# Two chained graph-attention layers over 32 graphs in hand-synchronised Bass: software-pipelined turns, shared PSUM job banks, split float32r products

A Trainium2 kernel in raw Bass, reviewed for correctness before it was run.

## The reference

~~~python
import numpy as np
import jax
import jax.numpy as jnp
def _softmax(x, axis=-1):
    return jax.nn.softmax(x, axis=axis)
def _gelu(x):
    return jax.nn.gelu(x, approximate=True)
def _silu(x):
    return jax.nn.silu(x)
def _sigmoid(x):
    return jax.nn.sigmoid(x)
def _layernorm(x, axis=-1, eps=1e-05):
    m = jnp.mean(x, axis=axis, keepdims=True)
    v = jnp.var(x, axis=axis, keepdims=True)
    return (x - m) / jnp.sqrt(v + eps)
def _scatter_add(tgt, idx, src, axis=0):
    return tgt.at[idx].add(src)
def _segment_sum(src, seg, n):
    return jax.ops.segment_sum(src, seg, n)
kernel_name = 'mk_adj_preln_d2_adj_r2_a4334b'
def setup_inputs(seed: int=0):
    np.random.seed(seed)
    _w = jnp.asarray
    def _rec_inputs():
        import jax
        import jax.numpy as jnp
        _gk = jax.random.key(seed)
        x = -0.0005207 + 1.001 * jax.random.normal(jax.random.fold_in(_gk, 1), (32, 256, 256), jnp.float32)
        _a = jax.random.bernoulli(jax.random.fold_in(_gk, 2), 0.0078125, (32, 256, 256))
        _a = jnp.logical_or(_a, jnp.swapaxes(_a, -1, -2))
        _a = jnp.logical_or(_a, jnp.eye(256, dtype=bool))
        adj = _a
        return (x, adj)
    x, adj = _rec_inputs()
    def _L0_gnn_setup():
        import jax, jax.numpy as jnp
        import numpy as np
        EMB = 256
        HEADS = 8
        HEAD_DIM = 64
        INNER = HEADS * HEAD_DIM
        B, S = (2, 1024)
        SCALE = HEAD_DIM ** (-0.5)
        MIN_SCORE = -1000000000.0
        LN_EPS = 1e-05
        key = jax.random.key(seed)
        ks = jax.random.split(key, 6)
        x = jax.random.normal(ks[0], (B, S, EMB), dtype=jnp.float32)
        graph_mask = jax.random.uniform(ks[1], (B, S, S)) < 0.05
        gamma = jnp.ones((EMB,), jnp.float32)
        beta = jnp.zeros((EMB,), jnp.float32)
        w_qkv = jax.random.normal(ks[2], (3 * INNER, EMB), jnp.float32) * EMB ** (-0.5)
        w_out = jax.random.normal(ks[3], (EMB, INNER), jnp.float32) * INNER ** (-0.5)
        b_out = jnp.zeros((EMB,), jnp.float32)
        return {'x': x, 'graph_mask': graph_mask, 'gamma': gamma, 'beta': beta, 'w_qkv': w_qkv, 'w_out': w_out, 'b_out': b_out}
    _L0_gnn_all = _L0_gnn_setup()
    _L0_gnn_in = {k: v for k, v in _L0_gnn_all.items() if k in ('gamma', 'beta', 'w_qkv', 'w_out', 'b_out')}
    del _L0_gnn_all
    def _L1_gnn_setup():
        import jax, jax.numpy as jnp
        import numpy as np
        QUERY_DIM = 256
        HEADS = 4
        DIM_HEAD = 64
        INNER = HEADS * DIM_HEAD
        B, N = (4, 1024)
        key = jax.random.key(seed)
        ks = jax.random.split(key, 6)
        s = 1.0 / np.sqrt(QUERY_DIM)
        x = jax.random.normal(ks[0], (B, N, QUERY_DIM), dtype=jnp.float32)
        adjacency_mask = jax.random.randint(ks[1], (B, N, N), 0, 2) > 0
        Wq = jax.random.normal(ks[2], (QUERY_DIM, INNER), dtype=jnp.float32) * s
        Wk = jax.random.normal(ks[3], (QUERY_DIM, INNER), dtype=jnp.float32) * s
        Wv = jax.random.normal(ks[4], (QUERY_DIM, INNER), dtype=jnp.float32) * s
        Wo = jax.random.normal(ks[5], (INNER, QUERY_DIM), dtype=jnp.float32) * (1.0 / np.sqrt(INNER))
        bo = jnp.zeros((QUERY_DIM,), dtype=jnp.float32)
        return {'x': x, 'adjacency_mask': adjacency_mask, 'Wq': Wq, 'Wk': Wk, 'Wv': Wv, 'Wo': Wo, 'bo': bo}
    _L1_gnn_all = _L1_gnn_setup()
    _L1_gnn_in = {k: v for k, v in _L1_gnn_all.items() if k in ('Wq', 'Wk', 'Wv', 'Wo', 'bo')}
    del _L1_gnn_all
    return {'x': x, 'adj': adj, 'L0_gnn_gamma': _L0_gnn_in['gamma'], 'L0_gnn_beta': _L0_gnn_in['beta'], 'L0_gnn_w_qkv': _L0_gnn_in['w_qkv'], 'L0_gnn_w_out': _L0_gnn_in['w_out'], 'L0_gnn_b_out': _L0_gnn_in['b_out'], 'L1_gnn_Wq': _L1_gnn_in['Wq'], 'L1_gnn_Wk': _L1_gnn_in['Wk'], 'L1_gnn_Wv': _L1_gnn_in['Wv'], 'L1_gnn_Wo': _L1_gnn_in['Wo'], 'L1_gnn_bo': _L1_gnn_in['bo']}
def reference(x, adj, L0_gnn_gamma, L0_gnn_beta, L0_gnn_w_qkv, L0_gnn_w_out, L0_gnn_b_out, L1_gnn_Wq, L1_gnn_Wk, L1_gnn_Wv, L1_gnn_Wo, L1_gnn_bo):
    import jax
    import jax.numpy as jnp
    def _L0_gnn_ref(x, graph_mask, gamma, beta, w_qkv, w_out, b_out):
        import jax, jax.numpy as jnp
        import numpy as np
        EMB = 256
        HEADS = 8
        HEAD_DIM = 64
        INNER = HEADS * HEAD_DIM
        B, S = (2, 1024)
        SCALE = HEAD_DIM ** (-0.5)
        MIN_SCORE = -1000000000.0
        LN_EPS = 1e-05
        bsz, seq_len, _ = x.shape
        mu = jnp.mean(x, axis=-1, keepdims=True)
        var = jnp.mean(jnp.square(x - mu), axis=-1, keepdims=True)
        h = (x - mu) * jax.lax.rsqrt(var + LN_EPS) * gamma + beta
        qkv = h @ w_qkv.T
        q, k, v = jnp.split(qkv, 3, axis=-1)
        q = q.reshape(bsz, seq_len, HEADS, HEAD_DIM)
        k = k.reshape(bsz, seq_len, HEADS, HEAD_DIM)
        v = v.reshape(bsz, seq_len, HEADS, HEAD_DIM)
        scores = jnp.einsum('bihd,bjhd->bhij', q, k) * SCALE
        eye = jnp.eye(seq_len, dtype=bool)[None]
        mask = graph_mask | eye
        scores = jnp.where(mask[:, None], scores, MIN_SCORE)
        probs = jax.nn.softmax(scores, axis=-1)
        out = jnp.einsum('bhij,bjhd->bihd', probs, v)
        out = out.reshape(bsz, seq_len, INNER)
        return out @ w_out.T + b_out
    def _L1_gnn_ref(x, adjacency_mask, Wq, Wk, Wv, Wo, bo):
        import jax, jax.numpy as jnp
        import numpy as np
        QUERY_DIM = 256
        HEADS = 4
        DIM_HEAD = 64
        INNER = HEADS * DIM_HEAD
        B, N = (4, 1024)
        scale = DIM_HEAD ** (-0.5)
        def split_heads(t):
            b, n, _ = t.shape
            return t.reshape(b, n, HEADS, DIM_HEAD).transpose(0, 2, 1, 3)
        q = split_heads(x @ Wq)
        k = split_heads(x @ Wk)
        v = split_heads(x @ Wv)
        sim = jnp.einsum('bhid,bhjd->bhij', q, k) * scale
        neg = -jnp.finfo(sim.dtype).max
        sim = jnp.where(adjacency_mask[:, None, :, :], sim, neg)
        attn = jax.nn.softmax(sim, axis=-1)
        out = jnp.einsum('bhij,bhjd->bhid', attn, v)
        out = out.transpose(0, 2, 1, 3).reshape(x.shape[0], x.shape[1], INNER)
        return out @ Wo + bo
    h = jnp.maximum(_layernorm(x, axis=-1), 0.0)
    x = x + _L0_gnn_ref(h, adj, L0_gnn_gamma, L0_gnn_beta, L0_gnn_w_qkv, L0_gnn_w_out, L0_gnn_b_out)
    h = jnp.maximum(_layernorm(x, axis=-1), 0.0)
    x = x + _L1_gnn_ref(h, adj, L1_gnn_Wq, L1_gnn_Wk, L1_gnn_Wv, L1_gnn_Wo, L1_gnn_bo)
    return x
_drawn_inputs = setup_inputs
def setup_inputs(seed=0):
    import zlib
    import numpy as np
    out = dict(_drawn_inputs(seed))
    spreads = {'L0_gnn_gamma': (1.0, 0.2),
     'L0_gnn_beta': (0.0, 0.1),
     'L0_gnn_b_out': (0.0, 0.1),
     'L1_gnn_bo': (0.0, 0.1)}
    factors = {}
    for name, (base, spread) in spreads.items():
        noise = np.random.default_rng([zlib.crc32(name.encode()), seed]).standard_normal(out[name].shape)
        drawn = base * np.exp(spread * noise) if base else spread * noise
        out[name] = jnp.asarray(drawn.astype(out[name].dtype))
    for name, factor in factors.items():
        out[name] = (out[name] * factor).astype(out[name].dtype)
    return out
~~~

## The kernel

A first version; none has passed the check yet.

The kernel runs both pre-norm attention layers for all 32 graphs as one software pipeline. In turn n, layer 0 works on graph n, layer 1 works on graph n-1, and loads, norms and projections run for neighbouring graphs. PE, ACT and DVE walk the same list of steps and jobs, and the per-turn semaphore targets are computed from closed-form counts, so one two-turn loop body covers turns 3 to 28. Projections and scores use high and low float32r parts with three products to stay close to fp32. The first relu and the two layer norms before layer 0 are folded into one scale, (var_r + eps·(var+eps))^-0.5.

~~~python
from contextlib import ExitStack
import concourse.bass as bass
from concourse import mybir
ALU = mybir.AluOpType
ACT = mybir.ActivationFunctionType
F32 = mybir.dt.float32
F32R = mybir.dt.float32r
BF16 = mybir.dt.bfloat16
U8 = mybir.dt.uint8
P = 128
HEAD = 64
PAIR = 2 * HEAD
EPS = 1e-5
MASKED = -3.0e38
LOWEST = -3.4e38
def graph_attention(nc, x, adj, w0, wo0, w1, wo1, gamma, beta, bias0, bias1, out):
    G, N, D = x.shape
    T = N // P
    K = D // P
    assert T == 2 and K == 2
    INNER0 = w0.shape[1] // 3
    INNER1 = w1.shape[1] // 3
    PAIRS0 = INNER0 // PAIR
    PAIRS1 = INNER1 // PAIR
    STEPS = PAIRS0 + PAIRS1
    SCALE = HEAD ** -0.5
    FIRST_TURN, LAST_TURN = -2, G + 1
    FULL_FIRST, FULL_LAST = 3, G - 4
    LOOPS = (FULL_LAST - FULL_FIRST + 1) // 2
    def exists(g):
        return 0 <= g < G
    def clamp(g):
        return min(max(g, 0), G)
    def step_exists(n, s):
        return exists(n) if s < PAIRS0 else exists(n - 1)
    def pairs_before(n, s):
        return (PAIRS0 * clamp(n) + PAIRS1 * clamp(n - 1) + (min(s, PAIRS0) if exists(n) else 0)
                + (max(s - PAIRS0, 0) if exists(n - 1) else 0))
    JOBS = {
        ("qk0", 0): (0, 1), ("qk0", 1): (1, 1), ("turn1", 0): (2, -1), ("out1", 0): (0, -2),
        ("qk1", 0): (1, -1), ("qk0", 2): (2, 1), ("v1", 0): (0, -1), ("qk0", 3): (1, 1),
        ("qk1", 1): (2, -1), ("turn0", 0): (0, 2), ("v0", 0): (1, 1), ("v0", 1): (0, 1), ("out0", 0): (2, 0),
    }
    EARLY = [[("qk0", 0)], [("turn1", 0), ("out1", 0)], [("qk0", 2)], [("qk0", 3)],
             [("turn0", 0), ("v0", 0)], [("out0", 0)]]
    LATE = [[("qk0", 1)], [("qk1", 0)], [("v1", 0)], [("qk1", 1)], [("v0", 1)], []]
    assert [j for s in range(STEPS) for j in EARLY[s] + LATE[s]] == list(JOBS)
    BANKS = 3
    SPLIT = ("qk0", "qk1", "turn0", "turn1")
    def job_exists(n, job):
        return exists(n + JOBS[job][1])
    def bank_jobs_before(n, job):
        bank, total = JOBS[job][0], 0
        for other, (b, shift) in JOBS.items():
            if b == bank:
                total += clamp(n + shift)
        for other in JOBS:
            if other == job:
                return total
            if JOBS[other][0] == bank and job_exists(n, other):
                total += 1
    def bank_jobs_through(n, job):
        return bank_jobs_before(n, job) + job_exists(n, job)
    def splits_before(n, job):
        total = sum(clamp(n + shift) for (name, _), (_, shift) in JOBS.items() if name in SPLIT)
        for other in JOBS:
            if other == job:
                return total
            if other[0] in SPLIT and job_exists(n, other):
                total += 1
    class Turn:
        def __init__(self, first, register=None):
            self.first, self.register = first, register
        def graph(self, shift):
            g = self.first + shift
            return g if self.register is None else self.register * 2 + g
        def rows(self, array, shift):
            g = self.first + shift
            return array[g] if self.register is None else array[g:][self.register * 2]
        def has(self, shift):
            return exists(self.first + shift)
    def after(turn, f):
        a = f(turn.first)
        if turn.register is None:
            return a
        per_pass = f(turn.first + 2) - a
        for m in range(turn.first, FULL_LAST - 1, 2):
            assert f(m + 2) - f(m) == per_pass
        return turn.register * per_pass + a
    def wait(eng, semaphore, turn, f):
        if f(turn.first) > 0 or (turn.register is not None and f(turn.first + 2) > 0):
            assert f(turn.first) >= 0
            eng.wait_ge(semaphore, after(turn, f))
    def run(eng, one_turn):
        for n in range(FIRST_TURN, FULL_FIRST):
            one_turn(Turn(n))
        with eng.Fori(0, LOOPS) as i:
            one_turn(Turn(FULL_FIRST, i))
            one_turn(Turn(FULL_FIRST + 1, i))
        for n in range(FULL_LAST + 1, LAST_TURN + 1):
            one_turn(Turn(n))
    x_d = x.rearrange("g (t p) d -> g p t d", p=P)
    adj_d = adj.rearrange("g (t p) m -> g p t m", p=P)
    out_d = out.rearrange("g (t p) d -> g p t d", p=P)
    with ExitStack() as ctx:
        def sb(name, shape, dt=F32):
            return ctx.enter_context(nc.sbuf_tensor(name, shape, dt))
        def bank(name):
            return ctx.enter_context(nc.psum_tensor(name, [P, 512], F32))
        def sem(name):
            return ctx.enter_context(nc.semaphore(name))
        W0, WO0 = 0, K * 3 * INNER0
        W1 = WO0 + PAIRS0 * D
        WO1 = W1 + K * 3 * INNER1
        WEND = WO1 + PAIRS1 * D
        weights = sb("weights", [P, WEND])
        weights_hi = sb("weights_hi", [P, WEND], F32R)
        weights_lo = sb("weights_lo", [P, WEND], F32R)
        def weight_views(tile):
            return (tile[:, W0:WO0].rearrange("p (k c) -> p k c", k=K),
                    tile[:, WO0:W1].rearrange("p (k c) -> p k c", k=PAIRS0),
                    tile[:, W1:WO1].rearrange("p (k c) -> p k c", k=K),
                    tile[:, WO1:WEND].rearrange("p (k c) -> p k c", k=PAIRS1))
        w0_raw, wo0_raw, w1_raw, wo1_raw = weight_views(weights)
        w0_hi, wo0_hi, w1_hi, wo1_hi = weight_views(weights_hi)
        w0_lo, wo0_lo, w1_lo, wo1_lo = weight_views(weights_lo)
        identity = sb("identity", [P, P])
        off_diagonal = sb("off_diagonal", [P, T, N], BF16)
        gamma_col = sb("gamma_col", [P, K])
        beta_col = sb("beta_col", [P, K])
        bias0_rows = sb("bias0_rows", [P, T, D])
        bias1_rows = sb("bias1_rows", [P, T, D])
        minus_half = sb("minus_half", [P, T])
        carrier = sb("carrier", [P, 1])
        x_in = sb("x_in", [P, T, D])
        relu_x = sb("relu_x", [P, T, D])
        h0 = sb("h0", [P, T, D])
        x_mid = sb("x_mid", [P, T, D])
        h1 = sb("h1", [P, T, D])
        stats = sb("stats", [P, 3, T, 6])
        moments = sb("moments", [P, 3, T, 2])
        eps_term = sb("eps_term", [P, 4, T])
        eps_tile = sb("eps_tile", [P, T])
        ln_scale = sb("ln_scale", [P, 2, T])
        x_again = sb("x_again", [P, T, D])
        residual0 = sb("residual0", [P, T, D])
        residual1 = sb("residual1", [P, T, D])
        y = sb("y", [P, T, D])
        adj0 = sb("adj0", [P, T, N], U8)
        adj1 = sb("adj1", [P, T, N], U8)
        mask_new = sb("mask_new", [P, T, N], BF16)
        mask0 = sb("mask0", [P, T, N], BF16)
        mask1 = sb("mask1", [P, T, N], BF16)
        h0T = sb("h0T", [P, K, N])
        h0T_hi = sb("h0T_hi", [P, 2, K, N], F32R)
        h0T_lo = sb("h0T_lo", [P, 2, K, N], F32R)
        h1T_hi = sb("h1T_hi", [P, K, N], F32R)
        h1T_lo = sb("h1T_lo", [P, K, N], F32R)
        qk0_hi = sb("qk0_hi", [P, 2, PAIRS0, 2 * N], F32R)
        qk0_lo = sb("qk0_lo", [P, 2, PAIRS0, 2 * N], F32R)
        qk1_hi = sb("qk1_hi", [P, PAIRS1, 2 * N], F32R)
        qk1_lo = sb("qk1_lo", [P, PAIRS1, 2 * N], F32R)
        values0 = sb("values0", [P, 2, T, INNER0])
        values1 = sb("values1", [P, T, INNER1])
        masked = sb("masked", [P, 2, 2, T, N])
        maxima = sb("maxima", [P, 2, 2, T])
        shift = sb("shift", [P, 2, 2, T])
        probs = sb("probs", [P, 2, 2, T, N])
        sums = sb("sums", [P, 2, 2, T])
        inverse = sb("inverse", [P, 2, 2, T])
        probsT = sb("probsT", [P, 2, 2, T, N])
        attn0_hi = sb("attn0_hi", [P, PAIRS0, N], F32R)
        attn0_lo = sb("attn0_lo", [P, PAIRS0, N], F32R)
        attn1_hi = sb("attn1_hi", [P, PAIRS1, N], F32R)
        attn1_lo = sb("attn1_lo", [P, PAIRS1, N], F32R)
        scores = [bank("scores_even"), bank("scores_odd")]
        turned = [bank("turned_even"), bank("turned_odd")]
        attended = bank("attended")
        jobs = [bank(f"jobs{b}") for b in range(BANKS)]
        w_loaded = [sem(f"w_loaded{c}") for c in range(4)]
        small_loaded = sem("small_loaded")
        x_loaded = sem("x_loaded")
        x_again_loaded = sem("x_again_loaded")
        adj0_loaded = sem("adj0_loaded")
        adj1_loaded = sem("adj1_loaded")
        y_stored = sem("y_stored")
        cleared = sem("cleared")
        constants = sem("constants")
        w_high = sem("w_high")
        w_low = sem("w_low")
        x_stats = sem("x_stats")
        x_moments = sem("x_moments")
        relu_written = sem("relu_written")
        relu_stats = sem("relu_stats")
        relu_moments = sem("relu_moments")
        eps0_written = sem("eps0_written")
        eps_squared_written = sem("eps_squared_written")
        var0_written = sem("var0_written")
        scale0_written = sem("scale0_written")
        h0_written = sem("h0_written")
        mid_stats = sem("mid_stats")
        mid_moments = sem("mid_moments")
        eps1_written = sem("eps1_written")
        scale1_written = sem("scale1_written")
        h1_written = sem("h1_written")
        residual0_written = sem("residual0_written")
        residual1_written = sem("residual1_written")
        mask_new_written = sem("mask_new_written")
        mask0_written = sem("mask0_written")
        mask1_written = sem("mask1_written")
        h0T_low = sem("h0T_low")
        high_written = sem("high_written")
        job_done = [sem(f"job_done{b}") for b in range(BANKS)]
        job_drained = [sem(f"job_drained{b}") for b in range(BANKS)]
        scores_done = sem("scores_done")
        scores_taken = sem("scores_taken")
        maxima_written = sem("maxima_written")
        shift_written = sem("shift_written")
        exps_written = sem("exps_written")
        inverse_written = sem("inverse_written")
        probs_written = sem("probs_written")
        turned_done = sem("turned_done")
        probsT_written = sem("probsT_written")
        attended_done = sem("attended_done")
        attn_high = sem("attn_high")
        attn_low = sem("attn_low")
        block = ctx.enter_context(nc.Block())
        def wait_job(eng, turn, job):
            wait(eng, job_done[JOBS[job][0]], turn, lambda n: bank_jobs_before(n, job) + 1)
        def wait_drained(eng, turn, job, later=0):
            wait(eng, job_drained[JOBS[job][0]], turn, lambda n: bank_jobs_through(n - later, job))
        def step_before(n, s):
            return (n, s - 1) if s else (n - 1, STEPS - 1)
        def has_step(turn, s):
            return step_exists(turn.first, s)
        def has_step_before(turn, s):
            return step_exists(*step_before(turn.first, s))
        @block.sync
        def _(sp):
            def load_weights():
                for c, (tile, source) in enumerate(((w0_raw, w0), (wo0_raw, wo0), (w1_raw, w1), (wo1_raw, wo1))):
                    sp.dma_start(tile, source.rearrange("(k p) c -> p k c", p=P)).then_inc(w_loaded[c], 16)
            def one_turn(turn):
                if turn.has(2):
                    wait(sp, relu_written, turn, lambda n: clamp(n + 2))
                    sp.dma_start(x_in[:, :, :], turn.rows(x_d, 2)).then_inc(x_loaded, 16)
                if turn.first == FIRST_TURN:
                    load_weights()
                if turn.has(1):
                    wait(sp, mask_new_written, turn, lambda n: clamp(n + 1))
                    sp.dma_start(adj0[:, :, :], turn.rows(adj_d, 1)).then_inc(adj0_loaded, 16)
                if turn.has(0):
                    wait(sp, residual0_written, turn, lambda n: clamp(n))
                    sp.dma_start(x_again[:, :, :], turn.rows(x_d, 0)).then_inc(x_again_loaded, 16)
                if turn.has(-1):
                    wait(sp, mask1_written, turn, lambda n: clamp(n - 1))
                    sp.dma_start(adj1[:, :, :], turn.rows(adj_d, -1)).then_inc(adj1_loaded, 16)
                if turn.has(-2):
                    wait(sp, job_drained[JOBS["out1", 0][0]], turn,
                               lambda n: bank_jobs_through(n, ("out1", 0)))
                    sp.dma_start(turn.rows(out_d, -2), y[:, :, :]).then_inc(y_stored, 16)
            run(sp, one_turn)
            sp.wait_ge(y_stored, 16 * G)
        @block.gpsimd
        def _(pool):
            pool.memset(identity[:, :], 0.0).then_inc(cleared, 1)
            pool.memset(off_diagonal[:, :, :], MASKED).then_inc(cleared, 1)
            pool.memset(minus_half[:, :], -0.5).then_inc(cleared, 1)
            pool.memset(eps_tile[:, :], EPS).then_inc(cleared, 1)
            pool.wait_ge(cleared, 4)
            pool.affine_select(out=identity[:, :], in_=identity[:, :], compare_op=ALU.not_equal, fill=1.0,
                               base=0, pattern=[[-1, P]], channel_multiplier=1).then_inc(constants, 1)
            pool.affine_select(out=off_diagonal[:, :, :], in_=off_diagonal[:, :, :],
                               compare_op=ALU.not_equal, fill=0.0, base=0, pattern=[[P, T], [-1, N]],
                               channel_multiplier=1).then_inc(constants, 1)
            def normalize(turn, s):
                for head in range(2):
                    wait(pool, inverse_written, turn, lambda n: 2 * pairs_before(n, s) + head + 1)
                    pair = probs[:, s % 2, head, :, :]
                    pool.tensor_tensor(pair, pair, inverse[:, s % 2, head, :].unsqueeze(2).to_broadcast([P, T, N]),
                                       ALU.mult).then_inc(probs_written, 1)
            def scale1(turn):
                wait(pool, mid_moments, turn, lambda n: clamp(n))
                pool.tensor_tensor(eps_term[:, 2, :], moments[:, 2, :, 1], eps_tile[:, :], ALU.add)\
                    .then_inc(eps1_written, 1)
                wait(pool, eps1_written, turn, lambda n: clamp(n))
                pool.tensor_tensor(ln_scale[:, 1, :], eps_term[:, 2, :], minus_half[:, :],
                                   ALU.pow).then_inc(scale1_written, 1)
            def scale0(turn):
                wait(pool, x_moments, turn, lambda n: clamp(n + 3))
                pool.tensor_tensor(eps_term[:, 0, :], moments[:, 0, :, 1], eps_tile[:, :], ALU.add)\
                    .then_inc(eps0_written, 1)
                wait(pool, eps0_written, turn, lambda n: clamp(n + 3))
                pool.tensor_tensor(eps_term[:, 3, :], eps_term[:, 0, :], eps_tile[:, :], ALU.mult)\
                    .then_inc(eps_squared_written, 1)
                wait(pool, eps_squared_written, turn, lambda n: clamp(n + 3))
                wait(pool, relu_moments, turn, lambda n: clamp(n + 3))
                pool.tensor_tensor(eps_term[:, 1, :], eps_term[:, 3, :], moments[:, 1, :, 1],
                                   ALU.add).then_inc(var0_written, 1)
                wait(pool, var0_written, turn, lambda n: clamp(n + 3))
                pool.tensor_tensor(ln_scale[:, 0, :], eps_term[:, 1, :], minus_half[:, :],
                                   ALU.pow).then_inc(scale0_written, 1)
            def one_turn(turn):
                for s in range(STEPS):
                    if s == 0 and turn.has(-1):
                        scale1(turn)
                    if s == 2 and turn.has(-1):
                        wait_drained(pool, turn, ("out1", 0))
                        wait_drained(pool, turn, ("out0", 0), later=1)
                        pool.tensor_tensor(residual1[:, :, :], x_mid[:, :, :], bias1_rows[:, :, :],
                                           ALU.add).then_inc(residual1_written, 1)
                    if s == 3 and turn.has(0):
                        wait(pool, x_again_loaded, turn, lambda n: 16 * clamp(n + 1))
                        wait_drained(pool, turn, ("out0", 0), later=1)
                        pool.tensor_tensor(residual0[:, :, :], x_again[:, :, :], bias0_rows[:, :, :],
                                           ALU.add).then_inc(residual0_written, 1)
                    if s == 3 and turn.has(2):
                        scale0(turn)
                    if has_step(turn, s):
                        normalize(turn, s)
            pool.wait_ge(small_loaded, 16 * 4)
            run(pool, one_turn)
        @block.scalar
        def _(act):
            act.dma_start(bias0_rows[:, :, :], bias0.partition_broadcast(P)).then_inc(small_loaded, 16)
            act.dma_start(bias1_rows[:, :, :], bias1.partition_broadcast(P)).then_inc(small_loaded, 16)
            act.dma_start(gamma_col[:, :], gamma).then_inc(small_loaded, 16)
            act.dma_start(beta_col[:, :], beta).then_inc(small_loaded, 16)
            for c, (a, b) in enumerate(((W0, WO0), (WO0, W1), (W1, WO1), (WO1, WEND))):
                act.wait_ge(w_loaded[c], 16)
                act.activation(weights_hi[:, a:b], weights[:, a:b], ACT.Copy).then_inc(w_high, 1)
            def exps(turn, s, head):
                wait(act, shift_written, turn, lambda n: 2 * pairs_before(n, s) + head + 1)
                wait(act, turned_done, turn, lambda n: max(2 * pairs_before(n, s) - 4 + head + 1, 0))
                for t in range(T):
                    last = act.activation(probs[:, s % 2, head, t, :], masked[:, s % 2, head, t, :], ACT.Exp,
                                          bias=shift[:, s % 2, head, t:t + 1], scale=SCALE,
                                          accum_out=sums[:, s % 2, head, t:t + 1])
                last.then_inc(exps_written, 1)
            def copy_turned(turn, s):
                k = (s - 1) % 2
                for head in range(2):
                    wait(act, turned_done, turn, lambda n: 2 * pairs_before(*step_before(n, s)) + head + 1)
                    act.activation(probsT[:, k, head, :, :], turned[head][:, :].rearrange("p (t n) -> p t n", t=T),
                                   ACT.Copy).then_inc(probsT_written, 1)
            def attended_high(turn, s):
                s = (s - 1) % STEPS
                layer0 = s < PAIRS0
                hi = attn0_hi[:, s, :] if layer0 else attn1_hi[:, s - PAIRS0, :]
                wait(act, attended_done, turn, lambda n: pairs_before(*step_before(n, (s + 1) % STEPS)) + 1)
                act.activation(hi, attended[:, 0:N], ACT.Copy).then_inc(attn_high, 1)
            def job(turn, j):
                name, p = j
                b, g_shift = JOBS[j]
                even = (turn.first + g_shift) % 2
                if not turn.has(g_shift):
                    return
                if name == "qk0":
                    wait_job(act, turn, j)
                    act.activation(qk0_hi[:, even, p, :], jobs[b][:, :], ACT.Copy).then_inc(high_written, 1)
                elif name == "qk1":
                    wait_job(act, turn, j)
                    act.activation(qk1_hi[:, p, :], jobs[b][:, :], ACT.Copy).then_inc(high_written, 1)
                elif name == "turn1":
                    wait_job(act, turn, j)
                    act.activation(h1T_hi[:, :, :], jobs[b][:, :].rearrange("p (k n) -> p k n", k=K),
                                   ACT.Relu).then_inc(high_written, 1)
                elif name == "turn0":
                    wait_drained(act, turn, j)
                    act.activation(h0T_hi[:, even, :, :], h0T[:, :, :], ACT.Copy).then_inc(high_written, 1)
                elif name == "v0":
                    wait_job(act, turn, j)
                    act.activation(values0[:, even, p, :], jobs[b][:, :], ACT.Copy)\
                       .then_inc(job_drained[b], 1)
                elif name == "v1":
                    wait_job(act, turn, j)
                    act.activation(values1[:, :, :], jobs[b][:, :].rearrange("p (t c) -> p t c", t=T),
                                   ACT.Copy).then_inc(job_drained[b], 1)
            def one_turn(turn):
                for s in range(STEPS):
                    if has_step_before(turn, s):
                        copy_turned(turn, s)
                    if has_step(turn, s):
                        exps(turn, s, 0)
                    for j in EARLY[s]:
                        job(turn, j)
                    if has_step(turn, s):
                        exps(turn, s, 1)
                    if has_step_before(turn, s):
                        attended_high(turn, s)
                    for j in LATE[s]:
                        job(turn, j)
            run(act, one_turn)
        @block.vector
        def _(dve):
            for c, (a, b) in enumerate(((W0, WO0), (WO0, W1), (W1, WO1), (WO1, WEND))):
                dve.wait_ge(w_high, c + 1)
                dve.tensor_tensor(weights_lo[:, a:b], weights[:, a:b], weights_hi[:, a:b].bitcast(F32),
                                  ALU.subtract).then_inc(w_low, 1)
            dve.wait_ge(small_loaded, 16 * 4)
            dve.wait_ge(constants, 2)
            def carry_waits():
                dve.memset(carrier[:, :], 0.0)
            def take_scores(turn, s):
                mask = mask0 if s < PAIRS0 else mask1
                k = s % 2
                wait(dve, scores_done, turn, lambda n: pairs_before(n, s) + 1)
                wait(dve, exps_written, turn, lambda n: max(2 * pairs_before(n, s) - 2, 0))
                if s == 0:
                    wait(dve, mask0_written, turn, lambda n: clamp(n + 1))
                if s == PAIRS0:
                    wait(dve, mask1_written, turn, lambda n: clamp(n))
                carry_waits()
                def take(head, t):
                    return dve.tensor_tensor_reduce(
                        out=masked[:, k, head, t, :], in0=scores[head][:, t * N:(t + 1) * N],
                        in1=mask[:, t, :], scale=1.0, scalar=LOWEST, op0=ALU.add, op1=ALU.max,
                        accum_out=maxima[:, k, head, t:t + 1])
                def make_shift(head):
                    if head == 0:
                        wait(dve, maxima_written, turn, lambda n: pairs_before(n, s) + 1)
                    else:
                        wait(dve, scores_taken, turn, lambda n: pairs_before(n, s) + 1)
                    dve.tensor_scalar(shift[:, k, head, :], maxima[:, k, head, :], -SCALE, None, ALU.mult)\
                       .then_inc(shift_written, 1)
                take(0, 0)
                take(0, 1).then_inc(maxima_written, 1)
                take(1, 0)
                make_shift(0)
                take(1, 1).then_inc(scores_taken, 1)
                make_shift(1)
            def invert(turn, s, head):
                k = s % 2
                wait(dve, exps_written, turn, lambda n: 2 * pairs_before(n, s) + head + 1)
                wait(dve, probs_written, turn, lambda n: max(2 * pairs_before(n, s) - 4 + head + 1, 0))
                dve.reciprocal(inverse[:, k, head, :], sums[:, k, head, :]).then_inc(inverse_written, 1)
            def attended_low(turn, s):
                s = (s - 1) % STEPS
                layer0 = s < PAIRS0
                hi = attn0_hi[:, s, :] if layer0 else attn1_hi[:, s - PAIRS0, :]
                lo = attn0_lo[:, s, :] if layer0 else attn1_lo[:, s - PAIRS0, :]
                wait(dve, attn_high, turn, lambda n: pairs_before(*step_before(n, (s + 1) % STEPS)) + 1)
                dve.tensor_tensor(lo, attended[:, 0:N], hi.bitcast(F32), ALU.subtract).then_inc(attn_low, 1)
            def find_moments(source, row, stats_done, moments_done, turn, count):
                for t in range(T):
                    last = dve.bn_stats(stats[:, row, t, :], source[:, t, :])
                last.then_inc(stats_done, 1)
                wait(dve, stats_done, turn, count)
                carry_waits()
                for t in range(T):
                    last = dve.bn_aggr(moments[:, row, t, :], stats[:, row, t, :])
                last.then_inc(moments_done, 1)
            def norm0_x(turn):
                count = lambda n: clamp(n + 3)
                wait(dve, scale0_written, turn, lambda n: clamp(n + 2))
                wait(dve, x_loaded, turn, lambda n: 16 * clamp(n + 3))
                find_moments(x_in, 0, x_stats, x_moments, turn, count)
                wait(dve, x_moments, turn, count)
                for t in range(T):
                    last = dve.tensor_scalar(relu_x[:, t, :], x_in[:, t, :], moments[:, 0, t, 0:1], 0.0,
                                             ALU.subtract, ALU.max)
                last.then_inc(relu_written, 1)
            def norm0_relu(turn):
                count = lambda n: clamp(n + 3)
                wait(dve, relu_written, turn, count)
                find_moments(relu_x, 1, relu_stats, relu_moments, turn, count)
            def norm0_apply(turn):
                wait(dve, scale0_written, turn, lambda n: clamp(n + 3))
                for t in range(T):
                    last = dve.tensor_scalar(h0[:, t, :], relu_x[:, t, :], moments[:, 1, t, 0:1],
                                             ln_scale[:, 0, t:t + 1], ALU.subtract, ALU.mult)
                last.then_inc(h0_written, 1)
            def norm1_moments(turn):
                count = lambda n: clamp(n)
                wait_drained(dve, turn, ("out0", 0), later=1)
                find_moments(x_mid, 2, mid_stats, mid_moments, turn, count)
            def norm1_apply(turn):
                wait(dve, scale1_written, turn, lambda n: clamp(n))
                for t in range(T):
                    last = dve.tensor_scalar(h1[:, t, :], x_mid[:, t, :], moments[:, 2, t, 0:1],
                                             ln_scale[:, 1, t:t + 1], ALU.subtract, ALU.mult)
                last.then_inc(h1_written, 1)
            def job(turn, j):
                name, p = j
                b, g_shift = JOBS[j]
                even = (turn.first + g_shift) % 2
                if not turn.has(g_shift):
                    return
                def wait_high():
                    wait(dve, high_written, turn, lambda n: splits_before(n, j) + 1)
                if name == "qk0":
                    wait_high()
                    dve.tensor_tensor(qk0_lo[:, even, p, :], jobs[b][:, :], qk0_hi[:, even, p, :].bitcast(F32),
                                      ALU.subtract).then_inc(job_drained[b], 1)
                elif name == "qk1":
                    wait_high()
                    dve.tensor_tensor(qk1_lo[:, p, :], jobs[b][:, :], qk1_hi[:, p, :].bitcast(F32),
                                      ALU.subtract).then_inc(job_drained[b], 1)
                elif name == "turn1":
                    wait_high()
                    dve.scalar_tensor_tensor(out=h1T_lo[:, :, :].rearrange("p k n -> p (k n)"), in0=jobs[b][:, :],
                                             scalar=0.0, in1=h1T_hi[:, :, :].rearrange("p k n -> p (k n)").bitcast(F32),
                                             op0=ALU.max, op1=ALU.subtract).then_inc(job_drained[b], 1)
                elif name == "turn0":
                    wait_job(dve, turn, j)
                    for k in range(K):
                        last = dve.tensor_scalar(h0T[:, k, :], jobs[b][:, k * N:(k + 1) * N], gamma_col[:, k:k + 1],
                                                 beta_col[:, k:k + 1], ALU.mult, ALU.add)
                    last.then_inc(job_drained[b], 1)
                elif name == "out0":
                    wait_job(dve, turn, j)
                    wait(dve, residual0_written, turn, lambda n: clamp(n + 1))
                    wait(dve, residual1_written, turn, lambda n: clamp(n))
                    dve.tensor_tensor(x_mid[:, :, :], jobs[b][:, :].rearrange("p (t d) -> p t d", t=T),
                                      residual0[:, :, :], ALU.add).then_inc(job_drained[b], 1)
                elif name == "out1":
                    wait_job(dve, turn, j)
                    wait(dve, residual1_written, turn, lambda n: clamp(n - 1))
                    wait(dve, y_stored, turn, lambda n: 16 * clamp(n - 2))
                    dve.tensor_tensor(y[:, :, :], jobs[b][:, :].rearrange("p (t d) -> p t d", t=T),
                                      residual1[:, :, :], ALU.add).then_inc(job_drained[b], 1)
            def h0_low(turn):
                wait(dve, high_written, turn, lambda n: splits_before(n, ("turn0", 0)) + 1)
                even = turn.first % 2
                dve.tensor_tensor(h0T_lo[:, even, :, :], h0T[:, :, :], h0T_hi[:, even, :, :].bitcast(F32),
                                  ALU.subtract).then_inc(h0T_low, 1)
            def make_mask0(turn):
                wait(dve, adj0_loaded, turn, lambda n: 16 * clamp(n + 2))
                dve.tensor_scalar(mask_new[:, :, :], adj0[:, :, :], -1.0, -MASKED, ALU.add, ALU.mult)\
                   .then_inc(mask_new_written, 1)
                wait(dve, mask_new_written, turn, lambda n: clamp(n + 2))
                dve.tensor_tensor(mask0[:, :, :], mask_new[:, :, :], off_diagonal[:, :, :], ALU.max)\
                   .then_inc(mask0_written, 1)
            def make_mask1(turn):
                wait(dve, adj1_loaded, turn, lambda n: 16 * clamp(n))
                dve.tensor_scalar(mask1[:, :, :], adj1[:, :, :], -1.0, -MASKED, ALU.add, ALU.mult)\
                   .then_inc(mask1_written, 1)
            def one_turn(turn):
                for s in range(STEPS):
                    if s == 0 and turn.has(-1):
                        norm1_moments(turn)
                    if s == PAIRS0 and turn.has(1):
                        make_mask0(turn)
                    if s == 2 and turn.has(-1):
                        make_mask1(turn)
                    if has_step(turn, s):
                        take_scores(turn, s)
                    if s == 0 and turn.has(-1):
                        norm1_apply(turn)
                    if s == 1 and turn.has(2):
                        norm0_x(turn)
                    if s == 2 and turn.has(2):
                        norm0_relu(turn)
                    if s == 5 and turn.has(2):
                        h0_low(turn)
                    if has_step(turn, s):
                        invert(turn, s, 0)
                    for j in EARLY[s]:
                        job(turn, j)
                    if has_step(turn, s):
                        invert(turn, s, 1)
                    if has_step_before(turn, s):
                        attended_low(turn, s)
                    if s == 3 and turn.has(2):
                        norm0_apply(turn)
                    for j in LATE[s]:
                        job(turn, j)
            run(dve, one_turn)
        @block.tensor
        def _(pe):
            def score(turn, s):
                if s < PAIRS0:
                    wait_drained(pe, turn, ("qk0", s), later=1)
                    hi, lo = qk0_hi[:, turn.first % 2, s, :], qk0_lo[:, turn.first % 2, s, :]
                else:
                    wait_drained(pe, turn, ("qk1", s - PAIRS0))
                    hi, lo = qk1_hi[:, s - PAIRS0, :], qk1_lo[:, s - PAIRS0, :]
                wait(pe, scores_taken, turn, lambda n: pairs_before(n, s))
                for t in range(T):
                    for c, (q, k) in enumerate(((hi, hi), (hi, lo), (lo, hi))):
                        for head in range(2):
                            rows = slice(HEAD * head, HEAD * (head + 1))
                            last = pe.matmul(scores[head][:, t * N:(t + 1) * N], q[rows, t * P:(t + 1) * P],
                                             k[rows, N:2 * N], start=(c == 0), stop=(c == 2))
                last.then_inc(scores_done, 1)
            def turn_probs(turn, s):
                k = (s - 1) % 2
                for head in range(2):
                    wait(pe, probs_written, turn, lambda n: 2 * pairs_before(*step_before(n, s)) + head + 1)
                    wait(pe, probsT_written, turn,
                         lambda n: max(2 * pairs_before(*step_before(n, s)) - 2 + head + 1, 0))
                    for t in range(T):
                        for c in range(T):
                            last = pe.transpose(turned[head][:, c * N + t * P:c * N + (t + 1) * P],
                                                probs[:, k, head, t, c * P:(c + 1) * P], identity[:, :])
                    last.then_inc(turned_done, 1)
            def attend(turn, s):
                k, at = (s - 1) % 2, (s - 1) % STEPS
                n_first = turn.first - (s == 0)
                if at == 0:
                    wait_drained(pe, turn, ("v0", 0), later=1)
                    wait_drained(pe, turn, ("v0", 1), later=1)
                if at == PAIRS0:
                    wait_drained(pe, turn, ("v1", 0))
                wait(pe, attn_low, turn, lambda n: pairs_before(*step_before(n, s)))
                wait(pe, probsT_written, turn, lambda n: 2 * pairs_before(*step_before(n, s)) + 2)
                for t in range(T):
                    for head in range(2):
                        if at < PAIRS0:
                            c = PAIR * at + HEAD * head
                            v = values0[:, n_first % 2, t, c:c + HEAD]
                        else:
                            c = PAIR * (at - PAIRS0) + HEAD * head
                            v = values1[:, t, c:c + HEAD]
                        last = pe.matmul(attended[HEAD * head:HEAD * (head + 1), 0:N], v,
                                         probsT[:, k, head, t, :], start=(t == 0), stop=(t == T - 1))
                last.then_inc(attended_done, 1)
            def products(out_ap, left, right, chunks):
                (left_hi, left_lo), (right_hi, right_lo) = left, right
                for c in range(chunks):
                    for m, (a, b) in enumerate(((left_hi, right_hi), (left_hi, right_lo), (left_lo, right_hi))):
                        last = pe.matmul(out_ap, a(c), b(c), start=(c == 0 and m == 0),
                                         stop=(c == chunks - 1 and m == 2))
                return last
            def parts(hi, lo, f):
                return (lambda c: f(hi, c)), (lambda c: f(lo, c))
            def job(turn, j):
                name, p = j
                b, g_shift = JOBS[j]
                if not turn.has(g_shift):
                    return
                even = (turn.first + g_shift) % 2
                if name in ("qk0", "v0"):
                    if turn.first == -1:
                        pe.wait_ge(w_low, 1)
                    wait(pe, h0T_low, turn, lambda n: clamp(n + 2))
                elif name in ("qk1", "v1"):
                    wait_drained(pe, turn, ("turn1", 0))
                elif name == "turn0":
                    wait(pe, h0_written, turn, lambda n: clamp(n + 3))
                elif name == "turn1":
                    wait(pe, h1_written, turn, lambda n: clamp(n))
                elif name == "out0":
                    if turn.first == 0:
                        pe.wait_ge(w_low, 4)
                    wait(pe, attn_low, turn, lambda n: pairs_before(n, PAIRS0))
                else:
                    wait(pe, attn_low, turn, lambda n: pairs_before(n, 0))
                wait(pe, job_drained[b], turn, lambda n: bank_jobs_before(n, j))
                if name == "qk0":
                    h = parts(h0T_hi, h0T_lo, lambda a, c: a[:, even, c, :])
                    for half in range(2):
                        at = half * INNER0 + p * PAIR
                        last = products(jobs[b][:, half * N:(half + 1) * N],
                                        parts(w0_hi, w0_lo, lambda a, c: a[:, c, at:at + PAIR]), h, K)
                elif name == "qk1":
                    h = parts(h1T_hi, h1T_lo, lambda a, c: a[:, c, :])
                    for half in range(2):
                        at = half * INNER1 + p * PAIR
                        last = products(jobs[b][:, half * N:(half + 1) * N],
                                        parts(w1_hi, w1_lo, lambda a, c: a[:, c, at:at + PAIR]), h, K)
                elif name == "v0":
                    last = products(jobs[b][:, 0:INNER0],
                                    parts(h0T_hi, h0T_lo, lambda a, c: a[:, even, c, p * P:(p + 1) * P]),
                                    parts(w0_hi, w0_lo, lambda a, c: a[:, c, 2 * INNER0:3 * INNER0]), K)
                elif name == "v1":
                    for t in range(T):
                        last = products(jobs[b][:, t * INNER1:(t + 1) * INNER1],
                                        parts(h1T_hi, h1T_lo, lambda a, c: a[:, c, t * P:(t + 1) * P]),
                                        parts(w1_hi, w1_lo, lambda a, c: a[:, c, 2 * INNER1:3 * INNER1]), K)
                elif name == "out0":
                    for t in range(T):
                        last = products(jobs[b][:, t * D:(t + 1) * D],
                                        parts(attn0_hi, attn0_lo, lambda a, c: a[:, c, t * P:(t + 1) * P]),
                                        parts(wo0_hi, wo0_lo, lambda a, c: a[:, c, :]), PAIRS0)
                elif name == "out1":
                    for t in range(T):
                        last = products(jobs[b][:, t * D:(t + 1) * D],
                                        parts(attn1_hi, attn1_lo, lambda a, c: a[:, c, t * P:(t + 1) * P]),
                                        parts(wo1_hi, wo1_lo, lambda a, c: a[:, c, :]), PAIRS1)
                else:
                    h = h0 if name == "turn0" else h1
                    for t in range(T):
                        for k in range(K):
                            last = pe.transpose(jobs[b][:, k * N + t * P:k * N + (t + 1) * P],
                                                h[:, t, k * P:(k + 1) * P], identity[:, :])
                last.then_inc(job_done[b], 1)
            def one_turn(turn):
                for s in range(STEPS):
                    if has_step(turn, s):
                        score(turn, s)
                    if has_step_before(turn, s):
                        turn_probs(turn, s)
                    for j in EARLY[s]:
                        job(turn, j)
                    if has_step_before(turn, s):
                        attend(turn, s)
                    for j in LATE[s]:
                        job(turn, j)
            pe.wait_ge(constants, 1)
            run(pe, one_turn)
def kernel(x, adj, L0_gnn_gamma, L0_gnn_beta, L0_gnn_w_qkv, L0_gnn_w_out, L0_gnn_b_out,
           L1_gnn_Wq, L1_gnn_Wk, L1_gnn_Wv, L1_gnn_Wo, L1_gnn_bo):
    import numpy as np
    import concourse.bacc as bacc
    from concourse.bass_utils import run_bass_kernel_spmd
    x = np.ascontiguousarray(x)
    D = x.shape[-1]
    arrays = {
        "x": x,
        "adj": np.ascontiguousarray(adj).view(np.uint8),
        "w0": np.ascontiguousarray(np.asarray(L0_gnn_w_qkv).T),
        "wo0": np.ascontiguousarray(np.asarray(L0_gnn_w_out).T),
        "w1": np.ascontiguousarray(np.concatenate([L1_gnn_Wq, L1_gnn_Wk, L1_gnn_Wv], axis=1)),
        "wo1": np.ascontiguousarray(L1_gnn_Wo),
        "gamma": np.ascontiguousarray(np.asarray(L0_gnn_gamma).reshape(D // P, P).T),
        "beta": np.ascontiguousarray(np.asarray(L0_gnn_beta).reshape(D // P, P).T),
        "bias0": np.ascontiguousarray(np.tile(np.asarray(L0_gnn_b_out), (x.shape[1] // P, 1))),
        "bias1": np.ascontiguousarray(np.tile(np.asarray(L1_gnn_bo), (x.shape[1] // P, 1))),
    }
    nc = bacc.Bacc("TRN2", target_bir_lowering=False, num_devices=1)
    args = [nc.dram_tensor(f"in_{name}", a.shape, mybir.dt.from_np(a.dtype), kind="ExternalInput").ap()
            for name, a in arrays.items()]
    args.append(nc.dram_tensor("out_x", x.shape, F32, kind="ExternalOutput").ap())
    graph_attention(nc, *args)
    result = run_bass_kernel_spmd(nc, [{f"in_{name}": a for name, a in arrays.items()}], core_ids=[0])
    return result.results[0]["out_x"]
~~~

## The check

The check is the build for the chip, then a run in the instruction-level simulator with its race detector on. The run must end, and the outputs must be finite and agree with the reference within bounds. The ways it can end:

A. it passes
B. a data race: two accesses to the same memory (SBUF, PSUM or DRAM) that nothing orders, a PSUM bank conflict among them
C. a semaphore race: a wait that different increments can meet, or an increment or clear that is not ordered with a wait and can change what the wait sees
D. deadlock or hang: instructions wait on each other for ever, whether the build finds the cycle, the simulator stops, or the run times out
E. NaN or inf turns up in an output or on the way
F. wrong values: finite, but they differ from the reference by more than the check allows
G. a read of memory that was never written or still holds another tile's data, or an access out of bounds
H. the build refuses the kernel: no space, an operand or instruction that the hardware rules do not allow, or a check of the builder such as low-precision accumulation
I. the chip stops the program with an error

## The review, before the run

**Space.** The SBUF tensors add up to about 200 KiB per partition (weights 72, qk0 32, masked/probs/probsT 24). The Trainium skill's SBUF page leaves about 208 KiB usable. PSUM takes 2+2+1+3 = 8 banks, exactly all of them. There are 54 semaphores.

**Job banks.** PE starts a job only after `wait(pe, job_drained[b], ..., bank_jobs_before(n, j))`. ACT and DVE both increment `job_drained`, but job i+1 cannot finish before drain i, so the increments are totally ordered. The split jobs `qk0`, `qk1` and `turn1` read the bank on ACT first. DVE then waits on `high_written`, so the two readers never overlap. ACT's split order equals the `JOBS` order, which the assert fixes.

**Step pipeline.** Let j be the pair index. STEPS and PAIRS0 are even, so slot s%2 equals j%2 even across the gaps at turns 0 and 32.
- `take_scores` waits exps ≥ 2j-2, which frees `masked` and `shift` from j-2.
- `exps` waits turned_done ≥ 2j-4+head+1, which frees `probs` from j-2.
- `invert` waits probs_written ≥ 2j-4+head+1, which frees `inverse`.
- `sums` is safe because `shift` for j follows DVE's `invert` of j-2.
- `turn_probs` waits probsT ≥ 2j-2+head+1, the copy of j-1.
- `copy_turned` has no direct wait for `probsT` reuse, but ACT already passed `attended_high` for j-2.
- `attend` waits attn_low ≥ j, so the `attended` bank is drained.

**Cross-turn buffers.**
- `h0T_hi`/`h0T_lo` slot n+2 replaces graph n, whose qk0 and v0 ran in turn n-1, before turn0 on PE.
- `qk0`, `values0`, `qk1`, `values1`, `attn0` and `attn1` are rewritten only after a later PE completion that follows their last read.
- `x_mid` is held by `residual1_written` ≥ clamp(n) in out0.
- `residual1` waits for out1 of the same turn; `residual0` waits for out0 of the previous turn.
- `moments` rows 0 and 1 are guarded by `scale0_written`, and row 2 by `scale1_written`.

**DMA.** Each reload waits for the consumer of the previous load (`relu_written`, `mask_new_written`, `residual0_written`, `mask1_written`). Two DMAs therefore never share a stream's semaphore in flight. The four small loads share one, but only the total of 64 is awaited. `y` waits for y_stored ≥ 16·clamp(n-2).

**Same-engine reads.** The DVE and Pool chains wait explicitly, for example stats→aggr, mask_new→mask0 and eps_term→pow.

**Loop.** The 13 passes cover turns 3 to 28. All shifts from -2 to +2 exist there, parity is constant, and `after` asserts linearity. The tail finishes at turn 33 with attend for (32,5) and out1 for graph 31.

**Deadlock.** Within a step PE runs score, turn_probs, EARLY, attend, LATE. ACT runs copy, exps0, EARLY, exps1, attended, LATE. DVE follows the same order. Every wait points to something earlier in that merged order. scale0 and scale1 on Pool precede their DVE consumers.

**PSUM flags.** The two heads of `score` use different banks. The two heads of `attend` use partitions 0–63 and 64–127 of one bank, so each `start` clears different quadrants, as the skill's PSUM page describes. Column groups sharing a bank run one after another. Every bank is fully written where it is read.

**Numerics.** Masked scores are about -3e38 and finite, in bf16 too. Times 0.125 they exponentiate to 0. Self-loops keep each row's maximum real. The folded norm matches the reference algebraically, gamma and beta are applied per transposed column, and relu follows the layer 1 transpose.

**Least trust.** Legality is the weakest area:
- float32r score matmuls with K=64 starting at partition 64;
- `tensor_tensor_reduce` with one PSUM and one bf16 operand;
- `ALU.pow` in a Pool `tensor_tensor`;
- the many register-valued waits inside `Fori`.

The code avoids float32r for the outputs at partition 64, and it places a `carrier` memset after the waits that precede the reduce and aggregate ops. Both suggest these limits were considered.

Chances: A 0.61, B 0.07, C 0.04, D 0.04, E 0.01, F 0.07, G 0.02, H 0.12, I 0.02.

Forecast: A

## The result

The version failed with a data race.

~~~text
RaceCondition: Single-core race (core 0)
WRITE(carrier) without proper synchronization with prior op WRITE(carrier) which is DVE instruction #94, but this WRITE is only synchronized with DVE instructions through #93.
Prior Instruction I-1752 : DVE Memset wait:S[relu_stats]>=3 out=[dt.float32@carrier_set:[[1, 128], [1, 1]]] mode=Const constant=0 
Current Instruction I-1767 : DVE Memset wait:S[exps_written]>=4 out=[dt.float32@carrier_set:[[1, 128], [1, 1]]] mode=Const constant=0 
~~~

## The repair

A later version passed the same check. Against the failing version:

~~~diff
--- before.py
+++ after.py
@@ -131,7 +131,7 @@
         bias0_rows = sb("bias0_rows", [P, T, D])
         bias1_rows = sb("bias1_rows", [P, T, D])
         minus_half = sb("minus_half", [P, T])
-        carrier = sb("carrier", [P, 1])
+        carrier = sb("carrier", [P, STEPS + 3])
         x_in = sb("x_in", [P, T, D])
         relu_x = sb("relu_x", [P, T, D])
         h0 = sb("h0", [P, T, D])
@@ -246,15 +246,9 @@
                     sp.dma_start(x_in[:, :, :], turn.rows(x_d, 2)).then_inc(x_loaded, 16)
                 if turn.first == FIRST_TURN:
                     load_weights()
-                if turn.has(1):
-                    wait(sp, mask_new_written, turn, lambda n: clamp(n + 1))
-                    sp.dma_start(adj0[:, :, :], turn.rows(adj_d, 1)).then_inc(adj0_loaded, 16)
                 if turn.has(0):
                     wait(sp, residual0_written, turn, lambda n: clamp(n))
                     sp.dma_start(x_again[:, :, :], turn.rows(x_d, 0)).then_inc(x_again_loaded, 16)
-                if turn.has(-1):
-                    wait(sp, mask1_written, turn, lambda n: clamp(n - 1))
-                    sp.dma_start(adj1[:, :, :], turn.rows(adj_d, -1)).then_inc(adj1_loaded, 16)
                 if turn.has(-2):
                     wait(sp, job_drained[JOBS["out1", 0][0]], turn,
                                lambda n: bank_jobs_through(n, ("out1", 0)))
@@ -377,6 +371,12 @@
                     act.activation(values1[:, :, :], jobs[b][:, :].rearrange("p (t c) -> p t c", t=T),
                                    ACT.Copy).then_inc(job_drained[b], 1)
             def one_turn(turn):
+                if turn.has(1):
+                    wait(act, mask_new_written, turn, lambda n: clamp(n + 1))
+                    act.dma_start(adj0[:, :, :], turn.rows(adj_d, 1)).then_inc(adj0_loaded, 16)
+                if turn.has(-1):
+                    wait(act, mask1_written, turn, lambda n: clamp(n - 1))
+                    act.dma_start(adj1[:, :, :], turn.rows(adj_d, -1)).then_inc(adj1_loaded, 16)
                 for s in range(STEPS):
                     if has_step_before(turn, s):
                         copy_turned(turn, s)
@@ -399,8 +399,8 @@
                                   ALU.subtract).then_inc(w_low, 1)
             dve.wait_ge(small_loaded, 16 * 4)
             dve.wait_ge(constants, 2)
-            def carry_waits():
-                dve.memset(carrier[:, :], 0.0)
+            def carry_waits(site):
+                dve.memset(carrier[:, site:site + 1], 0.0)
             def take_scores(turn, s):
                 mask = mask0 if s < PAIRS0 else mask1
                 k = s % 2
@@ -410,7 +410,7 @@
                     wait(dve, mask0_written, turn, lambda n: clamp(n + 1))
                 if s == PAIRS0:
                     wait(dve, mask1_written, turn, lambda n: clamp(n))
-                carry_waits()
+                carry_waits(s)
                 def take(head, t):
                     return dve.tensor_tensor_reduce(
                         out=masked[:, k, head, t, :], in0=scores[head][:, t * N:(t + 1) * N],
@@ -446,7 +446,7 @@
                     last = dve.bn_stats(stats[:, row, t, :], source[:, t, :])
                 last.then_inc(stats_done, 1)
                 wait(dve, stats_done, turn, count)
-                carry_waits()
+                carry_waits(STEPS + row)
                 for t in range(T):
                     last = dve.bn_aggr(moments[:, row, t, :], stats[:, row, t, :])
                 last.then_inc(moments_done, 1)
@@ -708,7 +708,7 @@
     D = x.shape[-1]
     arrays = {
         "x": x,
-        "adj": np.ascontiguousarray(adj).view(np.uint8),
+        "adj": np.ascontiguousarray(adj),
         "w0": np.ascontiguousarray(np.asarray(L0_gnn_w_qkv).T),
         "wo0": np.ascontiguousarray(np.asarray(L0_gnn_w_out).T),
         "w1": np.ascontiguousarray(np.concatenate([L1_gnn_Wq, L1_gnn_Wk, L1_gnn_Wv], axis=1)),
~~~

## Which parts matter

Each of these was run through the same check:

- only the part of the repair at lines 134 to 134 (from `carrier = sb("carrier", [P, 1])`) of the failing version: failed with a data race, as before
- only the part of the repair at lines 249 to 251 (from `if turn.has(1):`) of the failing version: deadlocked ("DeadlockException: Deadlock detected! / simulate(): machine quiescent with 63 timeline(s) still parked — deadlock: /   core 0 I-1668: parked on SemWait { wait: SyncWait { sync_type: semaphore, id: 107, ant_name: Some("adj0_loaded"), wait_mode: sem_ge_imm, wait_value: Some(16), wait_reg: None }, receive_overhead_ns: 7 }")
- only the part of the repair at lines 255 to 380 (from `if turn.has(-1):`) of the failing version: failed with a data race ("RaceCondition: Single-core race (core 0) / WRITE(adj0) without proper synchronization with prior op WRITE(adj0) that updates adj0_loaded to 16, but this WRITE only waited on adj0_loaded >= 0. Both are SDMA packets (numbered per (queue, engine) ring, over the whole run, in the order their producers registered them): prior is packets on HWDGE queue of SP (qSPDynamicHW) engines 0,1,2,3,4,5,6,7,8,9,10,11,12,13,14,15 (#6 on engine 0); current is packets on HWDGE queue of Activation (qActDynamicHW) engines 0,1,2,3,4,5,6,7,8,9,10,11,12,13,14,15 (#4 on engine 0)")
- the repair without its part at lines 134 to 134 (from `carrier = sb("carrier", [P, 1])`) of the failing version: was refused by the build ("IndexError: slice (Some(6), Some(7), None) for dimension 1 is out of range [0, 1] for [128, 1] /   line 551, in one_turn: norm0_x(turn) /   line 457, in norm0_x: find_moments(x_in, 0, x_stats, x_moments, turn, count)")
- the repair without its part at lines 249 to 251 (from `if turn.has(1):`) of the failing version: failed with a data race ("RaceCondition: Single-core race (core 0) / WRITE(adj0) without proper synchronization with prior op WRITE(adj0) that updates adj0_loaded to 16, but this WRITE only waited on adj0_loaded >= 0. Both are SDMA packets (numbered per (queue, engine) ring, over the whole run, in the order their producers registered them): prior is packets on HWDGE queue of SP (qSPDynamicHW) engines 0,1,2,3,4,5,6,7,8,9,10,11,12,13,14,15 (#6 on engine 0); current is packets on HWDGE queue of Activation (qActDynamicHW) engines 0,1,2,3,4,5,6,7,8,9,10,11,12,13,14,15 (#4 on engine 0)")
- the repair without its part at lines 255 to 380 (from `if turn.has(-1):`) of the failing version: deadlocked ("DeadlockException: Deadlock detected! / simulate(): machine quiescent with 63 timeline(s) still parked — deadlock: /   core 0 I-1668: parked on SemWait { wait: SyncWait { sync_type: semaphore, id: 107, ant_name: Some("adj0_loaded"), wait_mode: sem_ge_imm, wait_value: Some(16), wait_reg: None }, receive_overhead_ns: 7 }")

## Why

**The fault.** `carrier` is one column, `sb("carrier", [P, 1])`, and `carry_waits()` always writes all of it with `dve.memset(carrier[:, :], 0.0)`. It is called from `take_scores` in every existing step and from `find_moments` for three rows. Two of these writes reach the same bytes with no wait that orders them.

**Which two.** The prior memset waits for `relu_stats` ≥ 3. The count there is `clamp(n + 3)`, so it is the memset of `norm0_relu` in turn 0, step 2. The current one waits for `exps_written` ≥ 4. The target is 2·pairs_before(n, s) − 2, so pairs_before is 3, which is `take_scores` in turn 0, step 3.

**Why #93.** Inside `find_moments` the second `bn_stats` increments `relu_stats`, DVE waits for it, and the memset comes next. DVE has therefore observed that `bn_stats`, which is #93, and the memset is #94. A count of DVE instructions from the code puts this memset at 82. It becomes 94 if each of the 12 `tensor_tensor_reduce` calls before it counts twice. The Trainium skill's page "VectorE: DVE Perf Modes" says an op that also writes its accumulator is two instructions.

**Why nothing later covers it.** After #94 the second `bn_aggr` increments `relu_moments`, and only Pool waits for that. The DVE waits that follow lead back to older DVE work:
- `invert` in step 2 needs `exps_written` 5 and 6, whose shifts were made before `norm0_relu`.
- The `qk0` job and `attended_low` depend on PE and ACT work fed by earlier DVE results.
- `take_scores` in step 3 needs `scores_done` 4, which PE gives after `scores_taken` 3, also older than #94.

So no DVE wait between the two memsets covers #94. The first that does is `maxima_written` in `take_scores` of step 3, after the second memset; `scale0_written` in `norm0_apply` comes later still.

**Why the other sites passed until then.** A `take_scores` memset is covered by the wait for `maxima_written` in the same call. The one in `norm0_x` is covered by the wait for `x_moments`. In turns −2 and −1 no scores exist, and `norm0_apply` waits before the next memset. `norm1_moments`, followed at once by `take_scores` in step 0, has the same gap in turns 1 to 31. The run stopped before that could show.

**The repair.** Two edits work together: the widening to `[P, STEPS + 3]`, and `carry_waits(site)` writing `carrier[:, site:site + 1]`. Each site then meets only its own write of the turn before, and a DVE wait lies between: `maxima_written`, `x_moments`, `scale0_written` or `scale1_written`. This removes the overlap itself and does not merely hide it from the checker.

The widening alone "failed with a data race, as before", because every call still wrote the whole tile. Without the widening the build refused the slice 6:7 on one column.

**The rest.** The adjacency loads move from SP to ACT in two parts, and each half breaks alone.
- With SP's `adj0` load removed and ACT's not added, DVE's `make_mask0` in turn −1 waits for `adj0_loaded` ≥ 16. No instruction is left to increment it.
- With ACT's load added and SP's kept, both write `adj0` and nothing orders them.

Neither result concerns `carrier`. The dropped `.view(np.uint8)` does not touch it either.

**Not settled.** The two `carrier` edits without the move of the loads were not run. The code gives no reason why they should need it. Whether the move or the dropped view cures anything of its own is not shown.

## On a chip

Only the checker objects, as far as the code shows: every write to `carrier` stores 0.0 and no instruction reads it, so the order of two of them cannot change an output. This rests on the code; no run on a chip is shown.

## The review in hindsight

The review passed over `carrier` as a buffer. It wrote "The DVE and Pool chains wait explicitly, for example stats→aggr, mask_new→mask0 and eps_term→pow". That checks reads after writes along each chain, and says nothing of two writes by one engine.

Its only mention of the tile counts it as reassurance: "it places a `carrier` memset after the waits that precede the reduce and aggregate ops. Both suggest these limits were considered." The writers of that tile were never listed.

Listing them would have given `take_scores` and the three callers of `find_moments`, all on a single column. The next question is which DVE wait observes something issued after each memset. For `norm0_relu` in turn 0 the first is `maxima_written` in `take_scores` of step 3, which stands after that call's memset. For `norm1_moments` the next memset follows after two `bn_aggr`, with no such wait between.

The checks of the real data buffers were not contradicted by this run up to turn 0. B received 0.07, with nothing in the review pointing at this tile.

## What to carry to other kernels

In hand-synchronised code, list every written tile, dummy and scratch tiles included, and, PE's matmuls aside (except those from different row tiles of one tiling mode), treat two writes of the same bytes by the same engine as a pair that needs ordering. The `carrier` pairs that the checker had let pass were those where DVE had since waited on something issued after the first write. When several sites share one scratch target, check each consecutive pair of sites in program order, or give each site its own column and check each site against its own previous write. Widening the tile alone changes nothing while each call still writes all of it.
